# A change to a kernel

A Trainium2 kernel in raw Bass. Each change is traced through the code before it is run; then its result is given, and at the end why.

## The inputs

From the reference program:

~~~python
kernel_name = 'mk_decoder_preln_d1_seqx_r4_0c82c5'
~~~

The reference program's inputs, by name, type and shape:

~~~text
x: float32 [16, 128, 256]
ctx_1024: float32 [16, 128, 256]
mask_1x1xSxS2_bk0: bool [1, 1, 128, 128]
L0_attn_W_Q: float32 [16, 64, 256]
L0_attn_b_Q: float32 [16, 64]
L0_attn_W_K: float32 [16, 64, 256]
L0_attn_b_K: float32 [16, 64]
L0_attn_W_V: float32 [16, 64, 256]
L0_attn_b_V: float32 [16, 64]
L0_attn_W_O: float32 [16, 256, 64]
L0_attn_b_O: float32 [256]
L0_xattn_Wq: float32 [256, 256]
L0_xattn_bq: float32 [256]
L0_xattn_Wk: float32 [256, 256]
L0_xattn_bk: float32 [256]
L0_xattn_Wv: float32 [256, 256]
L0_xattn_bv: float32 [256]
L0_xattn_Wo: float32 [256, 256]
L0_xattn_bo: float32 [256]
L0_ffn_gate_w: float32 [8, 256]
L0_ffn_gate_b: float32 [8]
L0_ffn_rms_w: float32 [8]
L0_ffn_w1: float32 [8, 256, 512]
L0_ffn_b1: float32 [8, 512]
L0_ffn_w2: float32 [8, 512, 256]
L0_ffn_b2: float32 [8, 256]
~~~

## The kernel

This version passes the check below. Parts that the changes do not touch are left out, as marked.

~~~python
from collections import namedtuple
from contextlib import ExitStack
import concourse.bass as bass
from concourse import mybir
F32 = mybir.dt.float32
F32R = mybir.dt.float32r
U8 = mybir.dt.uint8
ALU = mybir.AluOpType
ACT = mybir.ActivationFunctionType
AX = mybir.AxisListType
P = 128
D = 256
KD = D // P
GROUPS = 4
TILES = 4
GT = TILES * P
# ... lines 17 to 21 left out
EXPERTS, HID = 8, 512
MCH = EXPERTS * HID // P
PIECE = 512
N1, N2 = 16, 4
# ... lines 26 to 33 left out
def nth(count, ph, g, i):
    return count.credit + GROUPS * sum(count.per[:ph]) + g * count.per[ph] + i + 1
# ... lines 36 to 47 left out
VJ = Count(0, (16, 2, 0))
VJ_F1 = Count(1, (16, 2, 0))
OPROJ = Count(2, (8, 2, 0))
GRP = Count(0, (1, 1, 1))
# ... lines 52 to 63 left out
def build(nc, x, ctxT, mask, pieces, gateT, biases, rows, out):
    with ExitStack() as ctx:
        def sb(name, shape, dt):
            return ctx.enter_context(nc.sbuf_tensor(name, shape, dt))
        def bank(name):
            return ctx.enter_context(nc.psum_tensor(name, [P, 512], F32))
        def sem(name):
            return ctx.enter_context(nc.semaphore(name))
# ... lines 72 to 81 left out
        V = region(4096).rearrange("p (r t h s c) -> p r t h s c", r=2, t=TILES, h=4, s=2)
        K = region(4096).rearrange("p (r s b h c) -> p r s b h c", r=2, s=2, b=TILES, h=2)
        Q = region(2048).rearrange("p (r s c) -> p r s c", r=2, s=2)
# ... lines 85 to 89 left out
        KP = arena[:, KEYS:KEYS + 2048].rearrange("p (r s c) -> p r s c", r=2, s=2)
        KS = arena[0:96, 4096:12288].rearrange("p (r u h t) -> p r u h t", r=2, u=4, h=2)
        QS = arena[0:96, 12288:16384].rearrange("p (r u t) -> p r u t", r=2, u=4)
        PT = sb("PT", [P, 2, 2, 512], F32R)
        XT = sb("XT", [P, 2, KD, GT], F32R)
        CT = [sb("CT", [P, 2, KD, GT], F32R)[:, :, :, :],
# ... lines 96 to 99 left out
        xs = sb("xs", [P, GROUPS * TILES, D], F32)
        xn = sb("xn", [P, TILES, D], F32)
        craw = sb("craw", [P, KD * GT], F32)
        yo = craw[:, :].rearrange("p (t d) -> p t d", t=TILES)
# ... lines 104 to 106 left out
        rowc = sb("rowc", [P, 2 * D + 2 * EXPERTS], F32)
        b2sum = sb("b2sum", [P, D], F32)
# ... lines 109 to 112 left out
        mhalf = sb("mhalf", [P, TILES], F32)
# ... lines 114 to 116 left out
        st = sb("st", [P, TILES, 6], F32)
        mv = sb("mv", [P, TILES, 2], F32)
        ve = sb("ve", [P, TILES], F32)
        rstd = sb("rstd", [P, TILES], F32)
        lg = sb("lg", [P, 5, TILES * EXPERTS], F32)
        gs = sb("gs", [P, 8, TILES], F32)
        oraw = sb("oraw", [P, 2, 512], F32)
        opart = sb("opart", [P, 512], F32)
        b2raw = sb("b2raw", [EXPERTS, D], F32)
        b2half = sb("b2half", [EXPERTS, 2, D], F32R)
        ones = sb("ones", [P, P], F32R)
        stage = nc.dram_tensor("stage", (2, 2, 2, P, GT), F32, kind="Internal").ap()
# ... lines 129 to 135 stand in the diff
        b2_ps = sem("b2_ps")
        b2_sum = sem("b2_sum")
        ready_b = sem("ready_b")
        c_in = sem("c_in")
# ... lines 140 to 144 left out
        w_split = sem("w_split")
# ... lines 146 to 170 left out
        v_ps = sem("v_ps")
        v_hi = sem("v_hi")
        v_lo = sem("v_lo")
# ... lines 174 to 187 left out
        ln_x = sem("ln_x")
# ... lines 189 to 205 left out
        pe_gate = sem("pe_gate")
        dve_gate = sem("dve_gate")
        pool_gate = sem("pool_gate")
        LGV = 12
# ... lines 210 to 215 stand in the diff
        V1 = ({9: (0, BOTH), 10: (1, BOTH)},
              {12: (0, (0,)), 13: (0, (1,)), 14: (1, (0,)), 15: (1, (1,))})
        XT1 = ((3, 4), (2, 3))
        ALL = tuple(range(TILES))
# ... lines 220 to 222 left out
        NORM_PARTED = {-3: ALL[:2], -2: ALL[2:]}
# ... lines 224 to 226 left out
        def opening(g):
            return isinstance(g, int) and g == 0
        def parted(ph, g):
            return ph == 0 and not opening(g) or ph == 1 and opening(g)
        def tokens_t(ph, g):
            if ph == 0:
                return XT if g % 2 else CT[0]
            return XA if ph == 1 and opening(g) else XT
        def steps(name, ph, g, v, lag=0):
            v -= lag
            ahead = ph == 2 or ph == 1 and g > 0
            if name == "quad":
                q = v - SCORES[ph]
                return [(q,)] if 0 <= q < QUADS else []
# ... lines 241 to 246 stand in the diff
            if name in ("qk_out", "v_out"):
                return [(j,) for j, halves in steps(name.split("_")[0], ph, g, v - 1) if 1 in halves]
            if name == "proj":
                q = v - SCORES[ph]
                if ph == 0:
                    return [(q // 2, (2 * (q % 2), 2 * (q % 2) + 1))] if 0 <= q < QUADS else []
                return {8: [(0, (0, 1))], 9: [(0, (2, 3))], 16: [(1, (0, 1))],
                        17: [(1, (2, 3))]}.get(q, [])
# ... lines 255 to 263 left out
            if parted(ph, g) and name in ("stats", "norm", "aggr"):
                tiles = {"stats": STATS1[1], "norm": NORM_PARTED, "aggr": {AGGR1[1]: None}}[name]
                return [] if v not in tiles else [()] if name == "aggr" else [(tiles[v],)]
            if parted(ph, g) and name[:2] == "xt":
                return []
            if name in ("stats", "norm"):
                tiles = (STATS1 if name == "stats" else NORM1)[ahead]
                return [(tiles[v],)] if v in tiles else []
# ... lines 272 to 281 left out
        def run(order, does, ph, g, earlier, slots=PERIOD, later=()):
# ... lines 283 to 314 left out
        def bank1(g, i):
            return (A0, A1)[(i + (g == 0)) % 2]
        def v2_raw(g, job):
            return bank1(g, 4 + job)[:, :].rearrange("p (u h c) -> p u h c", h=2, c=DH2)
# ... lines 319 to 322 left out
        def weight_ready(eng, j):
            i = WEIGHTS[j]
            if i in BY_DVE:
                eng.wait_ge(w_split, BY_DVE.index(i) + 1)
# ... lines 327 to 346 stand in the diff
             ("v", "v", (0, 0)), ("qk", "qk", (0, 0))),
            (("pv", "quad", (2, 5)), ("scores", "quad", (0, 0)), ("proj", "proj", (4, 6)),
             ("xt1", "xt1", (0, 0)), ("v", "v", (0, 0)), ("qk", "qk", (0, 0)),
             ("xt0", "xt0", (0, 0)), ("transpose", "quad", (1, 3))),
            (("xt1", "xt1", (0, 0)), ("qk", "qk", (0, 0)), ("v", "v", (0, 0)), ("xt0", "xt0", (0, 0))))
        ACT_ORDER = (
            (("probs", "quad", (2, 4)), ("xp", "xp_out", (0, 0)), ("v", "v_out", (0, 0)),
             ("qk", "qk_out", (0, 0)), ("exp", "quad", (0, 1)), ("out", "quad", (2, 5))),
            (("probs", "quad", (2, 4)), ("exp", "quad", (0, 1)), ("out", "quad", (2, 5)),
             ("xt1", "xt1_out", (0, 0)), ("v", "v_out", (0, 0)), ("qk", "qk_out", (0, 0)),
             ("xt0", "xt0_out", (0, 0))),
            (("xt1", "xt1_out", (0, 0)), ("qk", "qk_out", (0, 0)), ("v", "v_out", (0, 0)),
             ("xt0", "xt0_out", (0, 0))))
        DVE_ORDER = (
            (("inverse", "quad", (1, 2)), ("out", "quad", (3, 5)), ("probs", "quad", (2, 4)),
             ("max", "quad", (0, 0)), ("residual", "residual", (4, 6)),
             ("v", "v_out", (0, 0)), ("xp", "xp_out", (0, 0)), ("qk", "qk_out", (0, 0)), ("stats", "stats", (0, 0)),
             ("aggr", "aggr", (0, 0)), ("norm", "norm", (0, 0))),
            (("inverse", "quad", (1, 2)), ("probs", "quad", (2, 4)), ("out", "quad", (3, 5)),
             ("max", "quad", (0, 0)), ("xt1", "xt1_out", (0, 0)), ("v", "v_out", (0, 0)),
             ("qk", "qk_out", (0, 0)), ("xt0", "xt0_out", (0, 0)), ("stats", "stats", (0, 0)),
             ("aggr", "aggr", (0, 0)), ("norm", "norm", (0, 0)), ("residual", "residual", (4, 6))),
            (("xt1", "xt1_out", (0, 0)), ("qk", "qk_out", (0, 0)), ("v", "v_out", (0, 0)),
# ... lines 370 to 377 left out
             ("ctx", "ctx", (0, 0))),
            (("aggr", "aggr", (0, 0)),))
        block = ctx.enter_context(nc.Block())
# ... lines 381 to 391 stand in the diff
                weight_ready(sp, j - 4)
                sp.dma_start(wst[:, j % 4, :], pieces[w_piece(j)]).then_inc(w_in[j % 4], 16)
                if 6 <= j < 5 + GROUPS:
                    tokens(j - 5)
                if j == 10:
                    context(0)
            def experts(g):
                for j in range(4):
                    if isinstance(g, int):
                        weight_ready(sp, N1 + N2 - 4 + j)
                    else:
                        sp.wait_ge(e_split, g * 4 + j - 3)
                    sp.dma_start(wst[:, j, :], pieces[N1 + N2 + g * 4 + j]).then_inc(w_in[j], 16)
            def stack_free(g, r):
                if opening(g):
                    sp.wait_ge(k_zero, 2 * r + 2)
                    if r:
                        sp.wait_ge(oproj, nth(OPROJ, 0, GROUPS - 1, CHUNKS1 - 1))
                    else:
                        sp.wait_ge(qk_ps, nth(QK, 0, GROUPS - 1, 15))
                else:
                    sp.wait_ge(scores_ps, nth(SLOT, 1, g, 8 * r + 7 - QUADS))
            def stack_keys(g, r):
                sp.wait_ge(qk_lo, nth(QK_F1, 1, g, CROSS.index((r, 1))))
                if g > 0:
                    sp.wait_ge(kq_in[r], KQ_IN * g)
                for s in range(2):
                    sp.dma_start(stage[r, 0, s], KP[:, r, s, :].bitcast(F32)).then_inc(k_staged, 16)
                stack_free(g, r)
                sp.wait_ge(k_staged, STAGED * (2 * g + r + 1))
# ... lines 422 to 426 left out
            def stack_queries(g, r):
                sp.wait_ge(qk_lo, nth(QK_F1, 1, g, CROSS.index((r, 0))))
                if g > 0:
                    sp.wait_ge(kq_in[r], KQ_IN * g)
                for s in range(2):
                    sp.dma_start(stage[r, 1, s], Q[:, r, s, :].bitcast(F32)).then_inc(q_staged, 16)
                stack_free(g, r)
                sp.wait_ge(q_staged, STAGED * (2 * g + r + 1))
# ... lines 435 to 437 left out
            for g in range(GROUPS):
                if g + 1 < GROUPS:
                    sp.wait_ge(c_lo, nth(CTX, 1, g, 0))
# ... lines 441 to 446 left out
            with sp.Fori(0, GROUPS) as g:
                sp.wait_ge(fin, g + 1)
                sp.dma_start(out[g], yo).then_inc(out_dma, 16)
            sp.wait_ge(out_dma, GROUPS * 16)
        @block.tensor
        def _(pe):
            def three(acc, lhs, rhs, first=True, last=True, shared=False):
                for i, (a, b) in enumerate(((0, 0), (0, 1), (1, 0))):
                    mm = pe.matmul(acc, lhs[a], rhs[b], start=first and i == 0,
                                   stop=last and i == 2, skip_group_check=shared)
                return mm
# ... lines 458 to 462 left out
            def bank_free(g, i):
                if g > 0 and i == 0:
                    pe.wait_ge(v_lo, nth(VJ_F1, 1, g - 1, g == 1))
                elif g == 0 and i == 0:
                    pe.wait_ge(v_lo, nth(VJ_F1, 0, GROUPS - 1, 15))
# ... lines 468 to 474 left out
            def project_qk(ph, g, job, halves):
                if ph == 0:
                    c, is_k = job // 2, (job + 1) % 2
                    i, col, src, bank = 4 * (c // 2) + is_k, (c % 2) * P, tokens_t(ph, g), bank_qk(ph, g, job)
                    if not (opening(g) and job in (0, 1, 3)):
                        pe.wait_ge(qk_lo, nth(QK_F1, ph, g, job - 2 if opening(g) and job == 2 else job - 1))
                    if job == 0:
                        if opening(g):
                            keep_busy(5)
                        tokens_done(ph, g, KD - 1)
                else:
                    c, is_k = CROSS[job]
                    i, col, src, bank = N1 + is_k, c * P, CT[g % 2] if is_k else tokens_t(1, g), bank1(g, job)
                    if 0 in halves:
# ... lines 489 to 491 left out
                    else:
                        tokens_done(1, g, halves[-1])
                weight_ready(pe, w_order(i) - 1)
                for k in halves:
                    mm = three(bank[:, :], [piece(i, s, k, col, col + P) for s in (0, 1)],
                               [src[:, s, k, :] for s in (0, 1)], k == 0, k == KD - 1)
                if 1 in halves:
# ... lines 499 to 522 stand in the diff
                if 1 in halves:
                    mm.then_inc(v_ps, 1)
            def scores(ph, g, n):
                c = n // 2
# ... lines 527 to 530 left out
                if ph == 1 and n == 0 and opening(g):
# ... lines 532 to 538 left out
                for j in range(2):
                    b = 2 * (n % 2) + j
                    acc, at = S[n % 2][:, 256 * j:256 * (j + 1)], slice(b * P, (b + 1) * P)
                    if ph == 0:
                        r = c % 2
                        mm = three(acc, [Q[:, r, s, at] for s in (0, 1)],
                                   [K[:, r, s, b, :, :].rearrange("p h c -> p (h c)") for s in (0, 1)])
                    else:
                        r, u = c // 4, c % 4
                        mm = pe.matmul(acc.rearrange("p (h c) -> p h c", h=2), QS[:, r, u, at],
                                       KS[:, r, u, :, at], start=False, stop=True, skip_group_check=True)
                mm.then_inc(scores_ps, 1)
# ... lines 551 to 558 stand in the diff
                mm.then_inc(pt_ps, 1)
            def probs_v(ph, g, n):
                c = n // 2
                pe.wait_ge(pt_lo, nth(SLOT_F1, ph, g, n))
                if ph == 0 or n % 2 == 0:
                    pe.wait_ge(o_sum, nth(OUT_F1, ph, g, (n if ph == 0 else n // 2) - 1))
                if ph == 0:
                    cp = c // 2
                    if n % 4 < 2:
                        pe.wait_ge(v_lo, nth(VJ_F1, ph, g, 4 * cp + 2 * (n % 2) + 1))
                    for u in range(4):
                        b, h = 2 * (n % 2) + u // 2, u % 2
                        v4 = V[:, cp % 2, b, 2 * (c % 2) + h, :, :]
                        pe.matmul(O[:, u * P:(u + 1) * P], v4.rearrange("p s c -> p (s c)"),
                                  PT[:, n % 2, 0, u * P:(u + 1) * P], start=True, stop=False,
                                  skip_group_check=True)
                        mm = pe.matmul(O[0:DH1, u * P:(u + 1) * P], v4[:, 0, :],
                                       PT[:, n % 2, 1, u * P:(u + 1) * P], start=False, stop=True,
                                       skip_group_check=True)
                else:
                    if n < 2:
                        pe.wait_ge(v_lo, nth(VJ_F1, ph, g, n))
                    for u in range(4):
                        b, h = 2 * (n % 2) + u // 2, u % 2
                        mm = three(O[0:32, b * P:(b + 1) * P],
# ... lines 584 to 586 left out
                mm.then_inc(pv_ps, 1)
            def project_out(ph, g, c, tiles):
                chunks = CHUNKS1 if ph == 0 else 2
                if ph == 0:
                    pe.wait_ge(o_lo, nth(SPLIT_F2, ph, g, 2 * c + tiles[0] // 2))
                    i, k = 4 * (c // 2) + 3, c % 2
                else:
                    pe.wait_ge(o_lo, nth(SPLIT_F2, ph, g, c))
                    i, k = N1 + 3, c
                if c == 0:
                    if ph == 0 and opening(g):
# ... lines 598 to 600 left out
                for t in tiles:
                    mm = three(Y[t // 2][:, (t % 2) * D:(t % 2 + 1) * D],
                               [AT[:, c % 2, s, t * P:(t + 1) * P] for s in (0, 1)],
                               [piece(i, s, k, 0, D) for s in (0, 1)],
                               c == 0 and t % 2 == 0, c == chunks - 1, True)
# ... lines 606 to 616 stand in the diff
            def transpose_part(ph, g, i):
                pe.wait_ge(ln_x, nth(GRP, ph, g, 0))
                pe.wait_ge(v_lo, nth(VJ_F1, 0, g - 1 if ph == 0 else GROUPS - 1, 10 + i))
                pe.wait_ge(xp_lo, xpe(ph, g, i - 1))
                for j in range(2):
                    t, k = i // 2 * 2 + j, i % 2
                    mm = pe.transpose(A1[:, D + j * P:D + (j + 1) * P], xn[:, t, k * P:(k + 1) * P],
                                      ident[:, :])
                mm.then_inc(xp_ps, 1)
            def transpose_group(ph, g, k):
                if ph == 0 and opening(g):
                    free = (None, None)
                elif ph == 1 and g > 0:
                    free = ((v_lo, nth(VJ_F1, 1, g - 1, g > 1)), (qk_lo, nth(QK_F1, 1, g, 0)))
                else:
                    free = ((v_lo, nth(VJ_F1, ph, g, -1)), (qk_lo, nth(QK_F1, ph, g, -1)))
                transpose_tokens(ph, g, (A1, A0), free, (k,))
            def keep_busy(count):
                for _ in range(count):
# ... lines 636 to 642 stand in the diff
                    mm.then_inc(b2_ps, 1)
            pe.wait_ge(warm, 1)
            keep_busy(20)
            pe.wait_ge(ready, 2)
            def up(g, m):
# ... lines 648 to 651 left out
                for k in range(KD):
                    mm = three(H[m % 4][:, :], [arena[:, m * 2 * PIECE + s * PIECE + k * P:
# ... lines 654 to 656 left out
                mm.then_inc(f1_ps, 1)
            def down(g, m):
# ... lines 659 to 661 left out
                for t in range(TILES):
                    mm = three(Y[t // 2][:, (t % 2) * D:(t % 2 + 1) * D],
                               [PT[:, m % 2, s, t * P:(t + 1) * P] for s in (0, 1)],
                               [piece(m, s, 1, 0, D) for s in (0, 1)],
                               m == 0 and t % 2 == 0, m == MCH - 1, True)
                mm.then_inc(f2_ps, 1)
            def logits(g):
                pe.wait_ge(xt_lo, xte(2, g, KD - 1))
                for t in range(TILES):
                    for i, (k, s) in enumerate(((0, 0), (0, 1), (1, 0), (1, 1))):
                        mm = pe.matmul(T[:, t * 2 * EXPERTS:(t + 1) * 2 * EXPERTS],
# ... lines 673 to 675 left out
                mm.then_inc(lg_ps, 1)
# ... lines 677 to 686 left out
            attentions(pe, PE_ORDER, {
                "slot": between_slots,
                "scores": scores, "transpose": transpose_probs, "pv": probs_v, "proj": project_out,
                "qk": project_qk, "v": project_v,
# ... lines 691 to 693 left out
            def experts(g):
                first = isinstance(g, int) and g == 0
                last = isinstance(g, int) and g == GROUPS - 1
                lag = 4 if first else 2
                for m in range(5 if first else 0, MCH + lag):
                    if m == MCH - 1 and not last:
                        transpose_tokens(2, g + 1, (T, O), ((lg_v, g * LGV + 1), None))
                    if m < MCH:
                        up(g, m)
                    if m == 1 and not first:
                        logits(g)
                    if m == 5 and first:
                        down(g, 0)
                    if m >= lag:
                        down(g, m - lag)
            experts(0)
            with pe.Fori(1, GROUPS - 1) as g:
                experts(g)
# ... lines 712 to 717 stand in the diff
            at = 2 * D + 2 * EXPERTS
            act.dma_start(b2raw[:, :], rows[0:1, at:at + EXPERTS * D].rearrange("o (e d) -> (o e) d", e=EXPERTS)
                          ).then_inc(b2_in, 16)
            act.dma_start(msk[:, :], mask).then_inc(b_in, 16)
            act.dma_start(gst[:, :], gateT).then_inc(b_in, 16)
            def tokens_hi(ph, g, banks, halves=range(KD)):
                for k in halves:
                    act.wait_ge(xt_ps, xte(ph, g, k))
                    act.activation(tokens_t(ph, g)[:, 0, k, :], banks[k][:, :], ACT.Copy).then_inc(xt_hi, 1)
            def part_hi(ph, g, i):
                cols, k = slice(i // 2 * D, i // 2 * D + D), i % 2
                act.wait_ge(xp_ps, xpe(ph, g, i))
                act.wait_ge(v_ps, nth(VJ, 0, g - 1 if ph == 0 else GROUPS - 1, 11 + i))
                if ph == 0 and g >= 2:
                    act.wait_ge(qk_ps, nth(QK, 0, g - 2, 15))
                    act.wait_ge(v_ps, nth(VJ, 0, g - 2, 15))
                if ph == 1:
                    act.wait_ge(qk_ps, nth(QK, 0, GROUPS - 1, 11))
                act.activation(tokens_t(ph, g)[:, 0, k, cols], A1[:, D:2 * D], ACT.Copy).then_inc(xp_hi, 1)
            def weight_hi(i):
                j = w_order(i) - 1
                act.wait_ge(w_in[j % 4], 16 * (j // 4 + 1))
                scale = (DH1 ** -0.5 if i < N1 and i % 4 == 0 else DH2 ** -0.5 if i == N1 else 1.0)
                act.activation(arena[:, i * 2 * PIECE:i * 2 * PIECE + PIECE], wst[:, j % 4, :], ACT.Copy,
                               scale=scale).then_inc(w_hi, 1)
            def qk_evac(ph, g, job):
                if ph == 0:
                    c, is_k, bank = job // 2, (job + 1) % 2, bank_qk(ph, g, job)
                else:
                    (c, is_k), bank = CROSS[job], bank1(g, job)
                if ph == 0 and job == 0 and opening(g):
# ... lines 749 to 753 left out
                if not is_k:
                    col = (BQ1 if ph == 0 else BQ2) + c
                    last = act.activation(Q[:, c % 2, 0, :], bank[:, :], ACT.Identity,
                                          bias=bias[:, col:col + 1])
                elif ph == 0:
                    for h in range(2):
                        rows_ = slice(h * DH1, (h + 1) * DH1)
                        last = act.activation(K[rows_, c % 2, 0, :, h, :],
                                              bank[rows_, :].rearrange("p (b c) -> p b c", b=TILES),
                                              ACT.Identity, bias=bias[rows_, BK1 + c:BK1 + c + 1])
                        if h == 0:
                            last.then_inc(k_half, 1)
                else:
                    last = act.activation(KP[:, c, 0, :], bank[:, :], ACT.Identity,
# ... lines 768 to 779 stand in the diff
                        act.wait_ge(v_zero, 4 + 2 * g)
                    else:
                        act.wait_ge(pv_ps, nth(SLOT_F2, ph, g - 2, QUADS - 1))
                    act.activation(v2(g, 0, job), v2_raw(g, job), ACT.Copy).then_inc(v_hi, 1)
            def xt_evac(ph, g, k):
                tokens_hi(ph, g, (A1, A0), (k,))
            def exp_probs(ph, g, n):
                act.wait_ge(maxed, nth(SLOT, ph, g, n))
                act.wait_ge(pt_ps, nth(SLOT_F4, ph, g, n - 4))
                for u in range(4):
                    last = act.activation(probs[:, n % 4, u * P:(u + 1) * P],
                                          S[n % 2][:, u * P:(u + 1) * P], ACT.Exp,
                                          bias=nm[:, n % 4, u:u + 1], accum_out=rsum[:, n % 4, u:u + 1])
                last.then_inc(exped, 1)
            def probs_hi(ph, g, n):
                act.wait_ge(pt_ps, nth(SLOT_F4, ph, g, n))
                act.wait_ge(pv_ps, nth(SLOT_F2, ph, g, n - 2))
                act.activation(PT[:, n % 2, 0, :], T[:, :], ACT.Copy).then_inc(pt_hi, 1)
            def out_first(ph, g, n):
                c = n // 2
                if ph == 0:
                    act.wait_ge(pv_ps, nth(SLOT_F2, ph, g, n))
                    act.activation(opart[DH1:P, :], O[DH1:P, :], ACT.Copy).then_inc(o_part, 1)
                elif n % 4 == 3:
# ... lines 804 to 806 left out
                    act.activation(oraw[at:at + 32, r, :], O[0:32, :], ACT.Identity,
                                   bias=bias[0:32, BV2 + c:BV2 + c + 1]).then_inc(o_sum, 1)
            def expert_hi(m):
                at = m * 2 * PIECE
                act.wait_ge(w_in[m % 4], 16 * ((N1 + N2 + m) // 4 + 1))
# ... lines 812 to 817 left out
            def weights(ph, g, n):
# ... lines 819 to 824 left out
                        act.wait_ge(pv_ps, nth(SLOT_F2, 1, GROUPS - 2, QUADS - 1))
                    if m == 4:
                        act.wait_ge(scores_ps, nth(SLOT, 1, GROUPS - 1, QUADS - 1))
                    expert_hi(m)
# ... lines 829 to 835 stand in the diff
                        act.activation(gate[:, :, 0, :], gst[:, :].rearrange("p (k e) -> p k e", k=KD),
                                       ACT.Copy).then_inc(g_hi, 1)
            attentions(act, ACT_ORDER, {
                "exp": exp_probs, "probs": probs_hi, "out": out_first, "qk": qk_evac, "v": v_evac,
# ... lines 840 to 842 left out
            def experts(g):
                last = isinstance(g, int) and g == GROUPS - 1
                for m in range(MCH):
                    if not (isinstance(g, int) and g == 0 and m in GELU_AHEAD):
# ... lines 847 to 850 left out
                    if isinstance(g, int) and g == 0 and m + LEAD < MCH:
# ... lines 852 to 855 left out
                if not last:
                    tokens_hi(2, g + 1, (T, O))
# ... lines 858 to 862 left out
        def _(dve):
            def sub_lo(out_, src, hi, sem_):
                dve.tensor_tensor(out_, src, hi.bitcast(F32), ALU.subtract).then_inc(sem_, 1)
            def ln_stats(ph, g, t):
                tile_ = (g * TILES + t)
                dve.bn_stats(st[:, t, :], xs[:, tile_, :] if isinstance(tile_, int) else
                             xs[:, bass.ds(tile_, 1), :].rearrange("p a d -> p (a d)")
                             ).then_inc(ln_stat, 1)
            def ln_finish(ph, g):
                dve.wait_ge(ln_stat, nth(LNST, ph, g, TILES - 1))
                dve.sem_inc(dve_gate, 1)
                for t in range(TILES):
                    last = dve.bn_aggr(mv[:, t, :], st[:, t, :])
                last.then_inc(ln_aggr, 1)
                dve.wait_ge(ln_aggr, nth(GRP, ph, g, 0))
                dve.tensor_scalar(ve[:, :], mv[:, :, 1], LN_EPS, None, ALU.add).then_inc(ln_var, 1)
            def ln_apply(ph, g, tiles):
                dve.wait_ge(ln_rstd, nth(GRP, ph, g, 0))
                if ph == 0 and g > 1 or ph == 1 and g < 2:
                    dve.wait_ge(xp_ps, xpe(ph, g, -1) if parted(ph, g) else xpe(1, 0, 3))
                elif not (ph == 0 and g == 0):
                    dve.wait_ge(xt_ps, xte(0, 0, KD - 1) if ph == 0 else xte(ph, g, -1))
                for t in tiles:
                    tile_ = g * TILES + t
                    src = xs[:, tile_, :] if isinstance(tile_, int) else \
# ... lines 888 to 893 stand in the diff
                for k in halves:
                    dve.wait_ge(xt_hi, xte(ph, g, k))
                    to = tokens_t(ph, g)
                    last = dve.tensor_tensor(to[:, 1, k, :], banks[k][:, :], to[:, 0, k, :].bitcast(F32),
                                             ALU.subtract)
                    last.then_inc(xt_lo, 1)
            def part_lo(ph, g, i):
                cols, k, to = slice(i // 2 * D, i // 2 * D + D), i % 2, tokens_t(ph, g)
                dve.wait_ge(xp_hi, xpe(ph, g, i))
                sub_lo(to[:, 1, k, cols], A1[:, D:2 * D], to[:, 0, k, cols], xp_lo)
            def weight_lo(i):
                dve.wait_ge(w_hi, w_order(i))
                scale = (DH1 ** -0.5 if i < N1 and i % 4 == 0 else DH2 ** -0.5 if i == N1 else 1.0)
# ... lines 907 to 911 left out
            def qk_low(ph, g, job):
                if ph == 0:
                    c, is_k, bank = job // 2, (job + 1) % 2, bank_qk(ph, g, job)
                else:
                    (c, is_k), bank = CROSS[job], bank1(g, job)
# ... lines 917 to 920 left out
                if not is_k:
                    col = (BQ1 if ph == 0 else BQ2) + c
                    last = dve.scalar_tensor_tensor(Q[:, c % 2, 1, :], bank[:, :], bias[:, col:col + 1],
                                                    Q[:, c % 2, 0, :].bitcast(F32), ALU.add, ALU.subtract)
                elif ph == 0:
                    for h in range(2):
# ... lines 927 to 929 left out
                        last = dve.scalar_tensor_tensor(
                            K[rows_, c % 2, 1, :, h, :],
                            bank[rows_, :].rearrange("p (b c) -> p b c", b=TILES),
                            bias[rows_, BK1 + c:BK1 + c + 1],
                            K[rows_, c % 2, 0, :, h, :].bitcast(F32), ALU.add, ALU.subtract)
                else:
                    last = dve.scalar_tensor_tensor(KP[:, c, 1, :], bank[:, :], bias[:, BK2 + c:BK2 + c + 1],
# ... lines 937 to 946 stand in the diff
            def constants():
                dve.wait_ge(b_in, 64)
                dve.wait_ge(ready, 2)
# ... lines 950 to 960 left out
            def probs_low(ph, g, n):
                dve.wait_ge(pt_hi, nth(SLOT, ph, g, n))
                sub_lo(PT[:, n % 2, 1, :], T[:, :], PT[:, n % 2, 0, :], pt_lo)
            def out_sum(ph, g, n):
                c = n // 2
                if ph == 0:
                    dve.wait_ge(o_part, nth(PART, ph, g, n))
                    dve.wait_ge(o_lo, nth(SPLIT_F2, ph, g, n - 2))
                    o4 = O[0:DH1, :].rearrange("p (b h c) -> p b h c", b=2, h=2)
                    p4 = opart[DH1:P, :].rearrange("p (b h c) -> p b h c", b=2, h=2)
                    for h in range(2):
                        last = dve.scalar_tensor_tensor(
# ... lines 973 to 975 left out
                    last.then_inc(o_sum, 1)
                elif n % 4 == 1:
# ... lines 978 to 980 left out
                    dve.tensor_scalar(oraw[at:at + 32, r, :], O[0:32, :], bias[0:32, BV2 + c:BV2 + c + 1],
                                      None, ALU.add).then_inc(o_sum, 1)
            def add_residual(ph, g):
                dve.wait_ge(oproj, nth(OPROJ, ph, g, OPROJ.per[ph] - 1))
                for j in range(2):
                    at = g * TILES + 2 * j
                    dst = xs[:, bass.ds(at, 2), :] if not isinstance(at, int) else xs[:, at:at + 2, :]
                    last = dve.tensor_tensor(dst, Y[j][:, :].rearrange("p (t d) -> p t d", t=2), dst,
# ... lines 989 to 1001 stand in the diff
            def hidden_lo(g, m):
                dve.wait_ge(h_hi, nth(MSTEP, 2, g, m))
                sub_lo(PT[:, m % 2, 1, :], probs[:, m % 4, :], PT[:, m % 2, 0, :], h_lo)
            def expert_lo(m):
                at = m * 2 * PIECE
                dve.wait_ge(e_hi, m + 1)
                sub_lo(arena[:, at + PIECE:at + 2 * PIECE], wst[:, m % 4, :], arena[:, at:at + PIECE],
                       e_split)
            def weights(ph, g, n):
# ... lines 1011 to 1015 left out
                if ph == 0:
                    for i in LOW_BY_DVE.get((g, n), ()):
                        weight_lo(i)
                if ph == 0 and opening(g):
                    if n == 12:
                        constants()
                    if n == 15:
                        dve.wait_ge(g_hi, 1)
                        sub_lo(gate[:, :, 1, :], gst[:, :].rearrange("p (k e) -> p k e", k=KD),
                               gate[:, :, 0, :], g_split)
            attentions(dve, DVE_ORDER, {
                "max": row_max, "inverse": row_inverse, "probs": probs_low, "out": out_sum,
                "qk": qk_low, "v": v_low, "residual": add_residual, "stats": stats,
# ... lines 1029 to 1083 left out
            def finish(g):
# ... lines 1085 to 1089 left out
                for j in range(2):
                    last = dve.tensor_tensor(yo[:, 2 * j:2 * j + 2, :],
                                             Y[j][:, :].rearrange("p (t d) -> p t d", t=2),
                                             b2sum[:, :].unsqueeze(1).to_broadcast([P, 2, D]), ALU.add)
                last.then_inc(y_read, 1)
                dve.wait_ge(y_read, nth(GRP_F1, 2, g, 0))
                dve.wait_ge(ng_done, g + 1)
                for t in range(TILES):
                    at = g * TILES + t
                    src = xs[:, at, :] if isinstance(at, int) else \
                        xs[:, bass.ds(at, 1), :].rearrange("p a d -> p (a d)")
                    last = dve.scalar_tensor_tensor(yo[:, t, :], yo[:, t, :], gs[:, 7, t:t + 1], src,
                                                    ALU.mult, ALU.add)
                last.then_inc(fin, 1)
            def experts(g):
                last = isinstance(g, int) and g == GROUPS - 1
                for m in range(MCH):
# ... lines 1107 to 1114 left out
                    if not last:
                        if 20 <= m < 24:
                            if m == 20:
                                dve.wait_ge(x_ready, nth(GRP, 1, g + 1, 0))
# ... lines 1119 to 1132 left out
        def _(pool):
# ... lines 1134 to 1154 left out
            def inv_sqrt(ph, g):
                if ph == 0 and isinstance(g, int) and g == 0:
                    pool.wait_ge(ready_v, 1)
                pool.wait_ge(ln_var, nth(GRP, ph, g, 0))
# ... lines 1159 to 1168 left out
            def out_hi(ph, g, n):
                if ph == 0 or n % 8 == 7:
                    i, to, raw = out_split(ph, g, n)
# ... lines 1172 to 1175 left out
                    pool.tensor_copy(to[:, 0, :], raw).then_inc(o_hi, 1)
            def out_low(ph, g, n):
                if ph == 0 or n % 8 == 7:
                    i, to, raw = out_split(ph, g, n)
# ... lines 1180 to 1192 left out
            def split_context(ph, g, to, part):
# ... lines 1194 to 1196 left out
                if part == 0:
                    pool.wait_ge(c_in, nth(CTX, 1, to, 0) * 16)
                    if to == 0:
                        pool.wait_ge(qk_ps, nth(QK, 0, GROUPS - 2, 15))
                        pool.wait_ge(v_ps, nth(VJ, 0, GROUPS - 2, 15))
                    if to == 1:
                        pool.wait_ge(scores_ps, nth(SLOT, 0, GROUPS - 1, QUADS - 1))
                    if to > 1:
                        pool.wait_ge(qk_ps, nth(QK, 1, to - 2, 3))
                        pool.wait_ge(v_ps, nth(VJ, 1, to - 2, 1))
# ... lines 1207 to 1211 left out
                if part == 2:
                    pool.wait_ge(c_hi, nth(CTX, 1, to, 0))
# ... lines 1214 to 1257 left out
def kernel(**inputs):
# ... lines 1259 to 1262 left out
    def halves(w):
# ... lines 1264 to 1267 left out
    first = np.stack([wq, wk, wv, wo], axis=1).reshape(N1, P, PIECE)
# ... lines 1269 to 1296 left out
~~~

## The check

Each version is built for the chip and then run in the instruction-level simulator with its race detector on. The run must end, and the outputs must be finite and agree with the reference within bounds. A version can fail by a data race, a semaphore race, a deadlock, NaN or inf, wrong values, a read of memory that it has not written, or a refusal by the build. The simulator fills memory that was never written with NaN and refuses most reads of bytes that still belong to an earlier tile. The race detector takes semaphore waits and drains, with what follows from them, as order. Queue order serves between TensorE's matmuls and transposes, except in the row-tile case below; on another engine it does not order a compute instruction's write after an earlier compute instruction's read, whatever the distance. It also counts as data races, when nothing orders them, two engines on one PSUM bank and 32-partition quadrant, reads included; two matmuls from different row tiles of one tiling mode into one bank and quadrant; and two Pool instructions in which different Q7 cores both read or both write the same 16 partitions, the cores being counted from each operand's start partition. A wait on an engine's compute instruction covers its earlier compute instructions. Most reads of SBUF or PSUM bytes last written under another tensor's name are refused, padding included.

## Change 1, to the kernel above

~~~diff
--- before.py
+++ after.py
@@ -129,7 +129,9 @@
         A0, A1, S0, S1, T, O, Y0, Y1 = (bank(n) for n in ("A0", "A1", "S0", "S1", "T", "O", "Y0", "Y1"))
         S, Y = (S0, S1), (Y0, Y1)
         H = (A0, A1, S0, S1)
-        x_in = [sem("x_in0"), sem("x_in")]
+        x_tile = [sem(f"x_tile{t}") for t in range(TILES)]
+        x_in = sem("x_in")
+        ln_tile = sem("ln_tile")
         b_in = sem("b_in")
         b2_in = sem("b2_in")
         b2_split = sem("b2_split")
@@ -210,6 +212,8 @@
         XT_AT = 3
         SCORES = (7, 11)
         BOTH = (0, 1)
+        QK_OPEN = {4: (0, 1), 7: (2, 3)}
+        V_OPEN = {4: (0,), 5: (1,), 7: (2, 3)}
         QK1 = ({5: (0, BOTH), 6: (1, BOTH), 7: (2, BOTH), 8: (3, BOTH)},
                {0: (0, (0,)), 1: (0, (1,)), 4: (1, (0,)), 5: (1, (1,)),
                 6: (2, (0,)), 7: (2, (1,)), 8: (3, (0,)), 11: (3, (1,))})
@@ -241,6 +245,9 @@
             if name in ("qk", "v"):
                 if ph == 0:
                     j = v - XT_AT - 1
+                    if opening(g) and v < 8:
+                        jobs = (QK_OPEN if name == "qk" else V_OPEN).get(v, ())
+                        return [(i, BOTH) for i in jobs]
                     return [(j, BOTH)] if 0 <= j < 16 else []
                 jobs = (QK1 if name == "qk" else V1)[g > 0]
                 return [jobs[v]] if v in jobs else []
@@ -327,20 +334,22 @@
             else:
                 eng.wait_ge(w_low, BY_POOL.index(i) + 1)
         def weight_slots(g, n):
-            return {(0, 0): (1,), (0, 1): (0,), (0, 2): (2,), (0, 4): (4,), (0, 5): (5, 6), (0, 6): (8, 3),
-                    (0, 7): (9, 10), (0, 8): (7,), (0, 9): (12,), (0, 10): (13,), (0, 11): (14,),
-                    (0, 12): (11,), (0, 14): (15,), (1, 4): (16,), (1, 6): (17,), (1, 8): (18,),
+            return {(0, 0): (1,), (0, 1): (0,), (0, 2): (2,), (0, 4): (5, 6), (0, 6): (4,),
+                    (0, 8): (3, 9), (0, 9): (10,), (0, 10): (8, 7), (0, 11): (13,), (0, 12): (14,),
+                    (0, 13): (12,), (0, 14): (11,), (1, 2): (15,), (1, 4): (16,), (1, 6): (17,), (1, 8): (18,),
                     (1, 10): (19,)}.get((g, n), ())
         WEIGHTS = [i for g in range(2) for n in range(PERIOD) for i in weight_slots(g, n)]
-        LOW_BY_DVE = {(0, 0): (1,), (0, 2): (0, 2), (0, 5): (4,), (0, 7): (8,), (0, 10): (12,), (1, 5): (16,)}
+        LOW_BY_DVE = {(0, 0): (1,), (0, 4): (0, 2), (0, 7): (4,), (0, 11): (8,), (0, 14): (12,), (1, 5): (16,)}
         BY_DVE = [i for slot in LOW_BY_DVE.values() for i in slot]
         BY_POOL = [i for i in WEIGHTS if i not in BY_DVE]
         def bank_qk(ph, g, job):
             if ph == 0:
                 return {1: S1, 3: Y1}.get(job, A0) if opening(g) else A0
             return bank1(g, job)
-        def bank_v(g, job):
-            return {1: O, 2: T}.get(job, A1) if opening(g) else A1
+        def acc_v(g, job):
+            if opening(g) and job == 1:
+                return O[:, 0:D]
+            return A1[:, D:2 * D] if opening(g) and job == 3 else A1[:, 0:D]
         PE_ORDER = (
             (("scores", "quad", (0, 0)), ("proj", "proj", (4, 6)),
              ("pv", "quad", (2, 5)), ("transpose", "quad", (1, 3)), ("xp", "xp", (0, 0)),
@@ -381,11 +390,12 @@
         @block.sync
         def _(sp):
             def tokens(g):
-                sp.dma_start(xs[:, TILES * g:TILES * (g + 1), :], x[g]).then_inc(x_in[g > 0], 16)
+                sp.dma_start(xs[:, TILES * g:TILES * (g + 1), :], x[g]).then_inc(x_in, 16)
             def context(g):
                 sp.dma_start(craw[:, :].rearrange("p (k t) -> p k t", k=KD),
                              ctxT[g]).then_inc(c_in, 16)
-            tokens(0)
+            for t in range(2):
+                sp.dma_start(xs[:, t:t + 1, :], x[0][:, t:t + 1, :]).then_inc(x_tile[t], 16)
             for i in range(4):
                 sp.dma_start(wst[:, i, :], pieces[w_piece(i)]).then_inc(w_in[i], 16)
             for j in range(4, N1 + N2):
@@ -499,24 +509,26 @@
                     mm.then_inc(qk_ps, 1)
             def project_v(ph, g, job, halves):
                 if ph == 0:
-                    if not (opening(g) and job < 3):
-                        pe.wait_ge(v_lo, nth(VJ_F1, ph, g, 0 if opening(g) and job == 3 else job - 1))
+                    if opening(g) and job == 2:
+                        pe.wait_ge(v_lo, nth(VJ, ph, g, 0))
+                    elif not (opening(g) and job < 4):
+                        pe.wait_ge(v_lo, nth(VJ_F1, ph, g, job - 1))
                     if job == 0:
                         tokens_done(ph, g, KD - 1)
                     if job == 15:
                         pe.wait_ge(xp_lo, xpe(0, g + 1, 3))
-                    i, src, bank = 4 * (job // 4) + 2, tokens_t(ph, g), bank_v(g, job)
-                    tiles = [(job % 4, 0)]
+                    i, src = 4 * (job // 4) + 2, tokens_t(ph, g)
+                    tiles = [(job % 4, acc_v(g, job))]
                 else:
                     if 0 in halves:
                         bank_free(g, 4 + job)
                     pe.wait_ge(c_lo, nth(CTX, 1, g, 0))
-                    i, src, bank = N1 + 2, CT[g % 2], bank1(g, 4 + job)
-                    tiles = [(2 * job + h, h * D) for h in halves]
+                    i, src = N1 + 2, CT[g % 2]
+                    tiles = [(2 * job + h, bank1(g, 4 + job)[:, h * D:(h + 1) * D]) for h in halves]
                 weight_ready(pe, w_order(i) - 1)
-                for t, to in tiles:
+                for t, acc in tiles:
                     for k in range(KD):
-                        mm = three(bank[:, to:to + D],
+                        mm = three(acc,
                                    [src[:, s, k, t * P:(t + 1) * P] for s in (0, 1)],
                                    [piece(i, s, k, 0, D) for s in (0, 1)],
                                    k == 0, k == KD - 1)
@@ -551,8 +563,6 @@
             def transpose_probs(ph, g, n):
                 pe.wait_ge(normed, nth(SLOT, ph, g, n))
                 pe.wait_ge(pt_lo, nth(SLOT_F1, ph, g, n - 1))
-                if ph == 0 and opening(g) and n == 0:
-                    pe.wait_ge(v_lo, nth(VJ_F1, ph, g, 2))
                 for u in range(4):
                     mm = pe.transpose(T[:, u * P:(u + 1) * P], probs[:, n % 4, u * P:(u + 1) * P],
                                       ident[:, :])
@@ -606,11 +616,18 @@
                 if tiles[-1] == TILES - 1:
                     mm.then_inc(oproj, 1)
             def transpose_tokens(ph, g, banks, free, halves=range(KD)):
-                pe.wait_ge(ln_x, nth(GRP, ph, g, 0))
+                by_tile = ph == 0 and opening(g)
+                if not by_tile:
+                    pe.wait_ge(ln_x, nth(GRP, ph, g, 0))
                 for k in halves:
                     if free[k]:
                         pe.wait_ge(*free[k])
                     for t in range(TILES):
+                        if by_tile and k == 0:
+                            if t < TILES - 1:
+                                pe.wait_ge(ln_tile, t + 1)
+                            else:
+                                pe.wait_ge(ln_x, nth(GRP, ph, g, 0))
                         mm = pe.transpose(banks[k][:, t * P:(t + 1) * P], xn[:, t, k * P:(k + 1) * P],
                                           ident[:, :])
                     mm.then_inc(xt_ps, 1)
@@ -636,7 +653,7 @@
                     pe.matmul(S0[:, :].rearrange("p (u c) -> p u c", u=4), ones[:, :],
                               ones[:, :].unsqueeze(1).to_broadcast([P, 4, P]), start=True, stop=True)
             def sum_b2(ph, g, n):
-                if ph == 0 and opening(g) and n == 5:
+                if ph == 0 and opening(g) and n == 8:
                     pe.wait_ge(b2_split, 2)
                     for i in range(2):
                         mm = pe.matmul(Y0[:, 0:D], ones[0:EXPERTS, :], b2half[:, i, :], start=i == 0, stop=i == 1)
@@ -712,6 +729,8 @@
             experts(GROUPS - 1)
         @block.scalar
         def _(act):
+            for t in range(2, TILES):
+                act.dma_start(xs[:, t:t + 1, :], x[0][:, t:t + 1, :]).then_inc(x_tile[t], 16)
             act.dma_start(bias[:, :], biases).then_inc(b_in, 16)
             act.dma_start(rowc[:, :], rows[0:1, 0:2 * D + 2 * EXPERTS].to_broadcast(
                 [P, 2 * D + 2 * EXPERTS])).then_inc(b_in, 16)
@@ -768,12 +787,12 @@
                                           bias=bias[:, BK2 + c:BK2 + c + 1])
                 last.then_inc(qk_hi, 1)
             def v_evac(ph, g, job):
-                act.wait_ge(v_ps, nth(VJ, ph, g, job))
+                act.wait_ge(v_ps, nth(VJ, ph, g, 3 if ph == 0 and opening(g) and job == 2 else job))
                 if ph == 0:
                     cp, t = job // 4, job % 4
                     if t == 0 and (cp > 1 or not opening(g)):
                         act.wait_ge(pv_ps, nth(SLOT_F2, ph, g, 4 * (cp - 1) - 1))
-                    act.activation(V[:, cp % 2, t, :, 0, :], bank_v(g, job)[:, 0:256].rearrange("p (h c) -> p h c", h=4),
+                    act.activation(V[:, cp % 2, t, :, 0, :], acc_v(g, job).rearrange("p (h c) -> p h c", h=4),
                                    ACT.Copy).then_inc(v_hi, 1)
                 else:
                     if g < 2:
@@ -829,7 +848,7 @@
                 if ph == 0:
                     for i in weight_slots(g, n):
                         weight_hi(i)
-                    if opening(g) and n == 6:
+                    if opening(g) and n == 9:
                         act.wait_ge(b2_ps, 1)
                         act.activation(b2sum[:, :], Y0[:, 0:D], ACT.Copy).then_inc(b2_sum, 1)
                     if opening(g) and n == 15:
@@ -888,6 +907,8 @@
                         xs[:, bass.ds(tile_, 1), :].rearrange("p a d -> p (a d)")
                     last = dve.tensor_scalar(xn[:, t, :], src, mv[:, t, 0:1], rstd[:, t:t + 1],
                                              ALU.subtract, ALU.mult)
+                    if ph == 0 and opening(g) and t < TILES - 1:
+                        last.then_inc(ln_tile, 1)
                 if tiles[-1] == TILES - 1:
                     last.then_inc(ln_x, 1)
             def tokens_lo(ph, g, banks, halves=range(KD)):
@@ -937,10 +958,10 @@
                                                     KP[:, c, 0, :].bitcast(F32), ALU.add, ALU.subtract)
                 last.then_inc(qk_lo, 1)
             def v_low(ph, g, job):
-                dve.wait_ge(v_hi, nth(VJ, ph, g, job))
+                dve.wait_ge(v_hi, nth(VJ, ph, g, 3 if ph == 0 and opening(g) and job == 2 else job))
                 if ph == 0:
                     r, t = job // 4 % 2, job % 4
-                    sub_lo(V[:, r, t, :, 1, :], bank_v(g, job)[:, 0:256].rearrange("p (h c) -> p h c", h=4),
+                    sub_lo(V[:, r, t, :, 1, :], acc_v(g, job).rearrange("p (h c) -> p h c", h=4),
                            V[:, r, t, :, 0, :], v_lo)
                 else:
                     sub_lo(v2(g, 1, job), v2_raw(g, job), v2(g, 0, job), v_lo)
@@ -989,13 +1010,15 @@
                                              ALU.add)
                 last.then_inc(y_read, 1)
             def stats(ph, g, tiles):
-                if ph == 0:
-                    dve.wait_ge(x_in[not (isinstance(g, int) and g == 0)],
-                                16 if isinstance(g, int) and g == 0 else (GROUPS - 1) * 16)
-                else:
+                first = ph == 0 and opening(g)
+                if ph == 0 and not first:
+                    dve.wait_ge(x_in, (GROUPS - 1) * 16)
+                elif ph > 0:
                     dve.wait_ge(x_ready, nth(GRP, ph - 1, g, 0))
                     dve.sem_inc(dve_gate, 1)
                 for t in tiles:
+                    if first:
+                        dve.wait_ge(x_tile[t], 16)
                     ln_stats(ph, g, t)
             def xt_low(ph, g, k):
                 tokens_lo(ph, g, (A1, A0), (k,))
~~~

### Trace

1. The hunks in order.
 - Semaphores: the list `x_in` becomes four `x_tile`, one `x_in` and `ln_tile`.
 - Tables `QK_OPEN` and `V_OPEN`, read by `steps` for the opening group below slot 8.
 - `weight_slots` and `LOW_BY_DVE` are reordered.
 - `bank_v` becomes `acc_v`: opening job 1 in O, job 3 in A1 columns D to 2D, all others in A1 columns 0 to D.
 - SP loads tiles 0 and 1 of group 0; ACT loads tiles 2 and 3.
 - `project_v` gets new waits and takes its accumulator from `acc_v`.
 - `transpose_probs` loses its wait for V job 2.
 - `transpose_tokens` waits per tile in the opening.
 - `sum_b2` moves from slot 5 to 8, its evacuation from 6 to 9.
 - `v_evac` and `v_low` wait for job 3 at opening job 2.
 - `ln_apply` increments `ln_tile`; `stats` waits per tile.

2. Tile loads. SP increments `x_tile[0]` and `x_tile[1]` by 16, ACT `x_tile[2]` and `x_tile[3]`. `dve.wait_ge(x_tile[t], 16)` stands before each `ln_stats`. One DMA per semaphore, so 16 means that tile has landed, as the Trainium skill's DMA page requires. Groups 1 to 3 come from `tokens(j - 5)` at j = 6, 7, 8 and bring `x_in` to 48, which equals `(GROUPS - 1) * 16`. Both sides of each copy have shape [P, 1, D].

3. `ln_tile`. In the opening, tiles 0, 1, 2 increment it and tile 3 increments `ln_x`, so no instruction increments both. PE at k = 0 waits for 1, 2, 3, then `ln_x`. Half k = 1 follows on the same queue and needs all four tiles, which the `ln_x` wait has covered. DVE alone increments `ln_tile`, in order, so no different increment can meet a wait.

4. Schedule of the opening. V job 0 runs at slot 4, 1 at 5, 2 and 3 at 7, and from slot 8 `j = v - 4` gives 4, 5 and on. QK jobs 0 and 1 run at 4, 2 and 3 at 7, then 4 at 8. No job is skipped or doubled. The `_out` steps call `steps` with `v - 1`, so evacuations fall at slots 5, 6, 8, 9 in the same job order, and the counting semaphores keep their meaning.

5. QK banks. Job 0 uses A0, 1 S1, 2 A0, 3 Y1. Job 2 waits `nth(QK_F1, 0, 0, 0)`, job 0's low half. Job 4 waits for job 3's low half, which DVE does after job 2's, so A0 is free. Job 3 has no wait, and Y1 has no earlier printed user. The first projection lies at slot 11 or later, after the evacuation at 8; its opening wait is left out.

6. V jobs 2 and 3 share bank A1. Job 3's first matmul has start set and clears the written bits of the whole bank. The Trainium skill's PSUM page says that clears bits, not data, and job 2 has ended accumulating by then, so its columns stand. Could ACT read job 2's columns while PE writes job 3's? `v_evac` for job 2 waits `nth(VJ, 0, 0, 3)` = 4, so both are written first. Could DVE read A1 while ACT still reads job 3? `v_low` for job 2 waits for `v_hi` 4, after both ACT copies. Job 4 waits `nth(VJ_F1, 0, 0, 3)`, after both DVE reads.

7. The wait of V job 2: `pe.wait_ge(v_lo, nth(VJ, ph, g, 0))`. VJ has credit 0, so the value is 1. Every other wait on `v_lo` uses `VJ_F1`, credit 1. Is a credit really put on `v_lo`? `probs_v` in phase 1, g = 3, n = 1 waits for 1 + 64 + 6 + 1 + 1 = 73, while DVE makes 64 + 8 = 72 increments in total, so the passing code must add one elsewhere. Job 0's low half is therefore value 2, the value the removed line awaited for job 3. The new wait of 1 can be met by the credit alone and does not by itself protect A1 columns 0 to D, which DVE still has to read for job 0.

8. Does anything else order that read before job 2's write? PE in slot 7 runs `scores` first, then the others, then `v`, then `qk`. Quad 0 falls in slot 7, since `q = v - SCORES[0]` = 0. It reads Q and K of c = 0, made by QK jobs 1 and 0. Its wait is in the left-out lines, but it must cover job 1's low half, since the passing matmul reads `Q[:, r, s, at]` for s = 1 and that half comes from DVE. If slot 5 on DVE follows the first table of `DVE_ORDER`, which lists `v` before `qk`, it runs `v_low(0)`, then `qk_low(0)`, `qk_low(1)`. A wait on `qk_low(1)` would then cover DVE's earlier `v_low(0)`. That in turn waited on `v_hi`, so ACT's read is covered too. V job 2 follows that wait on PE. The weak wait is thus shadowed by the schedule change that pulls QK job 1 to slot 4.

9. Could the wait of 1 be a semaphore race, met by the credit or by job 0's increment? The line that adds the credit is left out. `pt_lo` at n = 0 waits for 1 in the same manner and is met by its credit. By step 8 both increments precede the PE wait anyway if the credit comes at the start.

10. O and T. Job 1 writes O at slot 5; the first PV is at slot 9 or later and waits `nth(VJ_F1, 0, 0, 1)` = 3, so jobs 0 and 1 have been read by DVE. T no longer holds a V job, so the wait removed from `transpose_probs` guarded nothing that remains. PV n = 1 waits for job 3, which covers job 2.

11. Weights. The order is 1, 0, 2, 5, 6, 4, 3, 9, 10, 8, 7, 13, 14, 12, 11, 15, 16 to 19: twenty, each once. DVE low halves against ACT high halves: 0 and 2 at slot 4 after 1 and 2; 4 at 7 after 6; 8 at 11 after 10; 12 at 14 after 13; 16 at (1, 5) after (1, 4). Staging reuse: load 5 (weight 4, slot 6) waits for weight 0 at DVE slot 4; load 9 (weight 8, slot 10) for weight 4 at DVE slot 7; load 13 (weight 12, slot 13) for weight 8 at DVE slot 11; load 17 for weight 12 at (0, 14). None points forward.

12. Uses. Slot 4 on PE needs 0, 1, 2; DVE's slot 4 work for 0 and 2 itself waits only for ACT slots 1 and 2. Slot 8 needs 5 and 6, slot 9 needs 4, slots 12 and 13 need 9, 10, 8, and the next four jobs need 13, 14, 12. Projections need 3 from slot 11, 7 from about 15, 11 from about 19 and 15 from about 23. All are prepared earlier.

13. Slot 8 as a possible cycle. PE's V job 4 waits for DVE's `v_low(3)` of slot 8. DVE first does `inverse` of quad 0, after ACT's `exp` of slot 7, and then `max` of quad 1, whose scores PE issues ahead of V. ACT lists `v` and `qk` before `exp`. The chain closes without a loop. `sum_b2` writes Y0 at slot 8 and is read at 9, before projection. Four more semaphores and legal operands raise no build question from the printed lines.

14. The riskiest access is V job 2's write to A1 under a wait one too low. The order from `scores` through `qk_low(1)` back to `v_low(0)` closes it, with the scores wait itself unseen. No other fault was found, so a pass is the forecast; a race on A1 is the alternative.

Verdict before the run: it passes the check (chance of passing: 75 in 100).

### Result

The version failed with a data race.

~~~text
PsumBankConflict: PSUM bank conflict (core 0): PE WRITE(A1) and the earlier Activation READ(A1) both use PSUM bank 1, partitions 0-31, and nothing orders them: the earlier instruction is Activation instruction #18 and engine PE is only synchronized with Activation instructions through #17.
Prior Instruction I-7843 : ACT Activation wait:S[v_ps]>=1 out=[dt.float32r@arena_set+20480:[[32768, 128], [128, 4], [1, 64]]] in=[dt.float32@A1_set:[[512, 128], [1, 256]], 0, 1, 0] func=ActivationFunctionType.Copy  update:S[v_hi]++1
Current Instruction I-420 :  PE Matmult wait:S[w_split]>=3 out=[dt.float32@A1_set:[[512, 128], [1, 256]]] in=[dt.float32r@arena_set+2048:[[32768, 128], [1, 256]], dt.float32r@CT_set+256:[[2048, 128], [1, 128]]] start_tensor_calc=True stop_tensor_calc=False tile_size=(128, 128) tile_position=(0, 0) 
~~~

## Trying a fix

Step 7 found it: V job 2's `v_lo` wait is 1, which the credit meets. Step 8's rescue through `scores` is refuted: ACT #18, job 0's `v_evac` (`v_ps` 1), stays unordered. The wait must count `v_low(0)`, so 2; printed neighbours already use `VJ_F1`.

~~~diff
--- before.py
+++ after.py
@@ -511,5 +511,5 @@
                 if ph == 0:
                     if opening(g) and job == 2:
-                        pe.wait_ge(v_lo, nth(VJ, ph, g, 0))
+                        pe.wait_ge(v_lo, nth(VJ_F1, ph, g, 0))
                     elif not (opening(g) and job < 4):
                         pe.wait_ge(v_lo, nth(VJ_F1, ph, g, job - 1))
~~~

With `VJ_F1` the value is 2, the credit plus `v_low(0)`, which itself waits for ACT's `v_hi`. Both reads of A1 then precede job 2's write. Job 1's increment follows the counted one on DVE, so it cannot race. Neither evacuation of job 0 needs PE's slot 7, so no cycle appears. The remaining risk is that another access was also argued safe through the unseen `scores` order. Chance of passing: 82 in 100.

The patched version passed the check.

The pass confirms that the raised wait orders job 0's reads of A1 before V job 2's write; the patched version was not run on a chip. The pass does not show which link of step 8 failed. The patch cures the fault and keeps both the early slots and the sharing of A1. It gives up only the chance of V job 2 starting before `v_low(0)`. The reading of 2 as the credit plus `v_low(0)` rests on a left-out line that adds the credit.

## Why change 1 failed

The rule on PSUM banks is in the check and in the Trainium skill's PSUM page, which says the chip does not arbitrate such accesses. If the two overlap, that page gives a collision error and mostly wrong data for the reader; if the write lands first, ACT copies job 2's values for job 0. Neither was run on a chip.

Before the change, opening job 2 used T, and job 3, the next user of A1, waited with `VJ_F1`.

The trace in hindsight. Step 7 had the weak wait: it "can be met by the credit alone". Step 8 then went wrong: "The weak wait is thus shadowed by the schedule change". It assumed that the order tables give the emitted order, that `scores` precedes V job 2 on PE, that the unseen wait in `scores` covers `qk_low(1)` and that `v` precedes `qk` in the evacuations. The message refutes the combination, since a wait on `qk_low(1)` issued after `v_low(0)` would have covered ACT's read. The message alone does not name the link that fails. On ACT the `qk` copies likely came first: the printed ACT work of 7 DMAs, 3 weights, 2 token copies, 2 weights and 3 `qk` copies makes 17, if no unseen instruction counts. With PE synchronized through #17 and not #18, `qk_low(1)` then likely came before `v_low(0)` on DVE too, so the link that fails is `v` before `qk`.

The printed code already showed a wait one too low on a bank's only direct guard, beside the job 3 wait it replaced, which used `VJ_F1`. That outweighed an inferred order. Step 14 repeated the error. Step 9 draws its last sentence from step 8, so that sentence falls with it. Step 13 reads the same order tables for its deadlock argument; its conclusion held, since the patched version ran to the end.

To carry over. When a change moves a job into a reused PSUM bank or other buffer, compute its wait with the semaphore's own credit and compare it with the sibling waits. Do not excuse a wait that the credit alone meets by an order inferred from schedule tables alone, without the waits that enforce it.
